# A change to a kernel

A Trainium2 kernel in Tile for eight cores. Each change is traced through the code before it is run; then its result is given, and at the end why.

## The inputs

From the reference program:

~~~python
kernel_name = 'mk_conv_attn_hybrid_d2_conv_nchw256_r4_436eb7'
~~~

The reference program's inputs, by name, type and shape, before any split over the cores:

~~~text
x: bfloat16 [16, 64, 16, 16]
L0_conv_W1: bfloat16 [64, 64]
L0_conv_b1: bfloat16 [64]
L0_conv_Wl: bfloat16 [9, 256, 128]
L0_conv_bl: bfloat16 [9, 128]
L0_conv_Wr: bfloat16 [9, 256, 128]
L0_conv_Wf: bfloat16 [128, 256]
L0_conv_bf: bfloat16 [256]
L0_conv_W2: bfloat16 [64, 64]
L0_conv_b2: bfloat16 [64]
L1_attn_W_in: bfloat16 [64, 256]
L1_attn_b_in: bfloat16 [256]
L1_attn_W_conv: bfloat16 [128, 128]
L1_attn_b_conv: bfloat16 [128]
L1_attn_A_log: bfloat16 [128, 16]
L1_attn_W_bc: bfloat16 [128, 32]
L1_attn_b_bc: bfloat16 [32]
L1_attn_W_dt: bfloat16 [128, 128]
L1_attn_b_dt: bfloat16 [128]
L1_attn_W_out: bfloat16 [128, 64]
L1_attn_b_out: bfloat16 [64]
L1_ffn_Wr: bfloat16 [64, 8]
L1_ffn_br: bfloat16 [8]
L1_ffn_ln_g: bfloat16 [8, 64]
L1_ffn_ln_b: bfloat16 [8, 64]
L1_ffn_W1: bfloat16 [8, 64, 256]
L1_ffn_b1: bfloat16 [8, 256]
L1_ffn_W2: bfloat16 [8, 256, 64]
L1_ffn_b2: bfloat16 [8, 64]
~~~

## The kernel

This version passes the check below. Parts that the changes do not touch are left out, as marked.

~~~python
import contextlib
import ml_dtypes
import numpy as np
import concourse.bass as bass
import concourse.tile as tile
from concourse import mybir
F = mybir.ActivationFunctionType
A = mybir.AluOpType
BF = mybir.dt.bfloat16
F32 = mybir.dt.float32
EDGES = [("A", "B"), ("B", "A"), ("A", "C"), ("C", "A"), ("B", "C"), ("C", "B"), ("A", "A"), ("B", "B"), ("C", "C")]
NODES = {"A": (0, 32), "B": (32, 48), "C": (48, 64)}
TYPES = "ABC"
def input_shard_spec():
    return {"x": (("core_a", "core_b", "hbm"), None, None, None)}
def const_tables():
    eye = np.eye(128, dtype=np.float32)
    M = np.zeros((128, 134), np.float32)
    mask = np.zeros((128, 134), np.float32)
    ind9 = np.zeros((128, 128), np.float32)
    for b in range(2):
        M[np.arange(64), 64 * b + np.arange(64)] = 1
# ... lines 23 to 37 left out
    diag8 = np.tile(np.eye(8, dtype=np.float32).reshape(1, 64), (128, 1))
    S = np.zeros((128, 16, 8, 16), np.float32)
# ... lines 40 to 56 left out
def kernel(tc, ins, outs):
# ... lines 58 to 68 left out
    ):
        def mm(dt=F32):
            return pmm.tile([128, 512], dt, name="mm")
        def big():
            return pbig.tile([128, 2, 256], F32, name="big")
        def W(shape, name, dt=BF):
            return wp.tile(shape, dt, name=name)
# ... lines 76 to 127 left out
        R = W([128, 2, 72], "R")
# ... lines 129 to 175 left out
        S = c3[:].rearrange("p (g m) -> p g m", g=16)
        junk = py.tile([128, 512], F32, name="yp")
        def warm(n, cols=512):
            for _ in range(n):
                nc.tensor.matmul(junk[:, 0:cols], wz[:, 0:128], wz[:, 0:cols], start=True, stop=True)
# ... lines 181 to 200 left out
        po = py.tile([128, 512], F32, name="yp")
# ... lines 202 to 235 left out
        for i, (src, dst) in enumerate(EDGES):
            lo, hi = NODES[dst]
            m = 128 + 2 * TYPES.index(src)
            for j in range(2):
                nc.tensor.matmul(
                    ov[:, :, lo:hi], wl[:, i, j, :],
                    hf[:, j, m : m + 2].unsqueeze(2).broadcast_to([128, 2, hi - lo]),
                    start=False, stop=(i == 8 and j == 1),
                )
        pw2 = mm(BF)
        nc.tensor.transpose(pw2[:, 0:128], w2bd[:], ident)
        w2T = W([128, 128], "w2T")
        nc.vector.tensor_copy(w2T[:], pw2[:, 0:128])
        orl = W([128, 128], "orl")
        nc.scalar.activation(orl[:], po[:, 0:128], F.Relu, scale=1.0 / 3)
        pT2 = mm(BF)
        nc.tensor.transpose(pT2[:, 0:128], win[:, 0:128], ident)
        winT = W([128, 128], "winT")
# ... lines 254 to 257 left out
        w2c = W([128, 128], "w2c")
        nc.scalar.copy(w2c[:], pw2c[:, 0:128])
        of = W([128, 256], "of")
        nc.vector.tensor_copy(of[:], pf[:, 0, :])
        b2bc = b2col[:, 0:1].broadcast_to([128, 256])
        nc.tensor.matmul(pxcv, cent, x[:], start=True, stop=False)
        nc.tensor.matmul(pxcv, cent, b2bc, start=False, stop=False)
        nc.tensor.matmul(pxcv, w2c[:], of[:], start=False, stop=True)
        pT = mm(BF)
        nc.tensor.transpose(pT[:, 0:32], vec[:], ident[0:32, 0:32])
        vt = W([128, 32], "vt", F32)
# ... lines 269 to 274 left out
        for b in range(2):
            r = slice(64 * b, 64 * b + 64)
            nc.vector.tensor_copy(wfu[r, b, :], pwf[r, 0:128])
            nc.gpsimd.tensor_copy(wing[r, b, :], win[r, 128:256])
        sq = W([128, 256], "sq")
        nc.scalar.activation(sq[:], pxcv, F.Square)
# ... lines 281 to 285 left out
        nc.vector.tensor_add(bfu[:, 0:1], pwf[:, 128:129], vt[:, 18:19])
        nc.vector.tensor_scalar(bfu[:, 1:2], bfu[:, 0:1], -1.0, None, A.mult)
        warm(1)
        pvv = big()
# ... lines 290 to 293 left out
        lr = W([128, 2, 256], "lr", F32)
        nc.scalar.activation(lr[:, 0, :], pvv[:, 0, :], F.Ln, bias=epsb[:])
        nc.scalar.activation(lr[:, 0, :], lr[:, 0, :], F.Exp, scale=-0.5)
        nc.tensor.matmul(pvv[:, 1, :], bd, sq[:], start=True, stop=True)
        tch = W([128, 256], "tch")
        pt = py.tile([128, 512], F32, name="yp")
# ... lines 300 to 304 left out
        wbr = W([128, 2, 8, 16], "wbr")
        nc.gpsimd.tensor_copy(wbr[:], wbc[:].rearrange("p (k n) -> p k n", k=2).unsqueeze(2).broadcast_to([128, 2, 8, 16]))
        w1a = W([128, 8, 256], "w1a")
        nc.gpsimd.memset(w1a[64:128], 0.0)
        xas = [W([128, 256], f"xa{b}") for b in range(2)]
        for b in range(2):
            nc.gpsimd.memset(xas[b][64:128, :], 0.0)
            nc.gpsimd.memset(xas[b][64:65, :], 1.0)
        nvt = W([128, 32], "nvt", F32)
        xc = W([128, 2, 256], "xc")
# ... lines 315 to 323 left out
        def sigmoid(src, nbias, shape, name):
            e = sp.tile(shape, F32, name=name)
            nc.scalar.activation(e[:], src, F.Exp, bias=nbias, scale=-1.0)
            nc.scalar.activation(e[:], e[:], F.Ln, bias=1.0)
            nc.scalar.activation(e[:], e[:], F.Exp, scale=-1.0)
            return e
        def front_a(b):
            if b == 0:
                z = W([128, 256], "z0", F32)
                nc.vector.tensor_mul(z[:], pz0[:, 0, :], lr[:, 0, :])
            else:
                pz = big()
                nc.tensor.matmul(pz[:, 0, :], wfu[:, b, :], xl[:], start=True, stop=True)
                z = pz[:, 0, :]
            e = sigmoid(z[:] if b == 0 else z, bfu[:, 1:2], [128, 256], "sg")
            yield
            nc.vector.scalar_tensor_tensor(xc[:, b, :], z[:] if b == 0 else z, bfu[:, 0:1], e[:], A.add, A.mult)
        def front_b(b):
            pdt, pbc = big(), big()
            nc.tensor.matmul(pdt[:, 0, :], wdt[:], xc[:, b, :], start=True, stop=True)
            if b == 0:
                pdt2 = py.tile([128, 512], F32, name="yp")
# ... lines 346 to 348 left out
            e2 = sp.tile([128, 256], F32, name="sp")
            nc.scalar.activation(e2[:], pdt[:, 0, :], F.Exp, bias=vt[:, 19:20])
            nc.scalar.activation(e2[:], e2[:], F.Ln, bias=1.0)
            m30 = sp.tile([128, 256], F32, name="m30")
            if b == 0:
                for k in range(2):
                    nc.scalar.activation(bcs[b][k][:], pbc[:, k, :], F.Identity, bias=vt[:, 20 + k : 21 + k])
                nc.scalar.copy(tch[:], pt[:, 0:256])
                nc.vector.tensor_scalar(m30[:], pdt2[:, 0:256], vt[:, 19:20], 30.0, A.add, A.max)
                nc.vector.memset(dt[:, b, 0:1], 1e30)
                nc.vector.tensor_tensor(dt[:, b, 1:256], e2[:, 1:256], m30[:, 1:256], A.min)
                nc.vector.scalar_tensor_tensor(u[:, b, 0:1], e2[:, 0:1], m30[:, 0:1], xc[:, b, 0:1], A.min, A.mult)
                nc.vector.tensor_mul(u[:, b, 1:256], dt[:, b, 1:256], xc[:, b, 1:256])
            else:
                nc.scalar.activation(m30[:], pdt[:, 0, :], F.Relu, bias=b30[:])
                for k in range(2):
                    nc.scalar.activation(bcs[b][k][:], pbc[:, k, :], F.Identity, bias=vt[:, 20 + k : 21 + k])
                yield
                nc.vector.scalar_tensor_tensor(dt[:, b, :], m30[:], 30.0, e2[:], A.add, A.min)
                yield
                nc.vector.tensor_mul(u[:, b, :], dt[:, b, :], xc[:, b, :])
            for gi in range(4 if b == 0 else 0, 16):
                nc.sync.dma_start(out=uss[b][:, gi, :], in_=u[8 * gi : 8 * gi + 8, b, :].unsqueeze(1).broadcast_to([8, 16, 256]))
            if b == 1:
                yield
                nc.vector.memset(dt[:, b, 0:1], 1e30)
        def gates_a():
            pgt = big()
            for b in range(2):
                nc.tensor.matmul(pgt[:, b, :], wing[:, b, :], xl[:], start=True, stop=True)
            e = sigmoid(pgt[:], nvt[:, 17:18], [128, 2, 256], "sgg")
            yield
            nc.vector.scalar_tensor_tensor(gate[:], pgt[:], vt[:, 17:18], e[:], A.add, A.mult)
        def prep_a():
            pl = mm(BF)
            nc.tensor.transpose(pl[0:64, 0:16], lgb[:], ident[0:16, 0:16])
            nc.vector.tensor_scalar(lgbT[:, 0:8], pl[0:64, 0:8], (1.0 + 1e-5) ** -0.5, None, A.mult)
            nc.vector.tensor_copy(lgbT[:, 8:16], pl[0:64, 8:16])
            nc.vector.tensor_scalar(nvt[:], vt[:], -1.0, None, A.mult)
            nc.vector.tensor_scalar(aneg[:], aneg[:], -1.0, None, A.mult)
            nc.vector.tensor_scalar(b30[:], vt[:, 19:20], -30.0, None, A.add)
        def prep_w1(es):
            for e in es:
                nc.vector.tensor_scalar(w1a[0:64, e, :], w1f[:, e, :], lgbT[:, e : e + 1], None, A.mult)
        def prep_b():
            zb = W([64, 8, 8], "zb")
            nc.gpsimd.tensor_mul(zb[:], diag8[0:64, :].rearrange("p (e k) -> p e k", e=8), lgbT[:, 8:16].unsqueeze(2).broadcast_to([64, 8, 8]))
            pr = mm()
            c64 = cent[0:64, 0:64]
            nc.tensor.matmul(pr[0:64, 0:8], c64, wrt[:], start=True, stop=True)
            nc.tensor.matmul(pr[64:128, 0:8], c64, wrt[:], start=True, stop=True)
            nc.tensor.matmul(pr[:, 8:16], ones[:, 0:128], brr[:], start=True, stop=True)
            pwT = mm(BF)
            nc.tensor.transpose(pwT[0:64, 0:128], wout[:], ident)
            nc.scalar.copy(R[0:64, 0, 64:72], pr[0:64, 0:8])
            nc.scalar.copy(R[64:128, 1, 64:72], pr[64:128, 0:8])
            nc.scalar.copy(brb[:], pr[:, 8:16])
            nc.scalar.copy(woT[:, 0:128], pwT[0:64, 0:128])
            yield
            pbb = mm()
            nc.tensor.matmul(pbb[0:8, 0:256], ident[0:8, 0:8], b1f[:], start=True, stop=False)
            for e in range(8):
                nc.tensor.matmul(pbb[0:8, 0:256], zb[:, e, :], w1f[:, e, :], start=False, stop=(e == 7))
            b1e = W([8, 256], "b1e")
            nc.scalar.copy(b1e[:], pbb[0:8, 0:256])
            nc.sync.dma_start(out=w1a[64:65, :, :], in_=b1e[:])
            yield
            pwo = mm()
            nc.tensor.matmul(pwo[:, 0:8], woT[:, 0:128], R[0:64, 0, 64:72], start=True, stop=True)
            nc.tensor.matmul(pwo[0:1, 8:16], woT[:, 128:129], R[0:64, 0, 64:72], start=True, stop=True)
            nc.scalar.copy(wo[:, 64:72], pwo[:, 0:8])
            nc.scalar.copy(bo[:, 64:72], pwo[0:1, 8:16])
            yield
        mines = [W([128, 256], f"mine{b}") for b in range(2)]
        nc.gpsimd.tensor_copy(R[0:64, 0, 0:64], ident[0:64, 0:64])
        nc.gpsimd.tensor_copy(R[64:128, 1, 0:64], ident[64:128, 64:128])
        nc.gpsimd.tensor_copy(wo[:, 0:64], wout[:])
        yps, a_, bb_ = {}, {}, {}
        fl = lambda t: t[:].rearrange("p k t -> p (k t)")
        four = lambda t: fl(t).rearrange("p (g t) -> p g t", g=4)
        POOL_BB = (3, 6, 8, 12, 14)
        a1 = W([128, 2, 16, 128], "a1", F32)
# ... lines 431 to 434 left out
        def split(s):
            return (s - 8) // 4, 4 * (s % 4)
        def decay(s):
            b, c = divmod(s, 8)
            pa = big()
            for k in (0, 1, 0, 1) if s > 1 else (0, 1):
                nc.tensor.matmul(pa[:, k, :], S[:, 2 * c + k, :], dt[:, b, :], start=True, stop=True)
            if b == 0:
                a_[s] = ap_.tile([128, 2, 256], F32, name="a")
            for k in range(2):
                gi = 2 * c + k
                sc = aneg[:, gi : gi + 1]
                if b == 0:
                    nc.scalar.activation(a_[s][:, k, :], pa[:, k, :], F.Exp, scale=sc)
                else:
                    nc.scalar.activation(a1[:, :, gi, :], pa[:, k, :].rearrange("p (h t) -> p h t", h=2), F.Exp, scale=sc)
        def drive(s):
            b, c = divmod(s, 8)
            bb = cp.tile([128, 2, 256], BF, name="bb", bufs=6)
            eng = nc.gpsimd if s in POOL_BB else nc.vector
            if s < 2:
                brep = bcs[b][0][:].unsqueeze(1).broadcast_to([128, 2, 256])
                pu = mm()[:].rearrange("p (k t) -> p k t", k=2)
                for k in range(2):
                    nc.tensor.matmul(pu[:, k, :], S[:, 2 * c + k, :], u[:, b, :], start=True, stop=True)
                for k in (0, 1) if s == 0 else (slice(0, 2),):
                    nc.vector.tensor_mul(bb[:, k], pu[:, k], brep[:, k])
            elif b == 0:
                brep = bcs[b][0][:].unsqueeze(1).broadcast_to([128, 2, 256])
                eng.tensor_mul(bb[:], uss[b][:, 2 * c : 2 * c + 2, :], brep)
            else:
                h, g0 = split(s)
                brep = bcs[b][0][:, tss[h]].unsqueeze(1).broadcast_to([128, 4, 128])
                eng.tensor_mul(four(bb), uss[b][:, g0 : g0 + 4, tss[h]], brep)
            bb_[s] = bb
        hs = {}
        def scan(s):
            bb = fl(bb_.pop(s))
            op = nc.vector.tensor_tensor_scan
            if s < 8:
                h = cp.tile([128, 2, 256], BF, name="h")
                a = fl(a_.pop(s))
                for r in (slice(0, 256), slice(256, 512)) if s == 0 else (slice(0, 512),):
                    op(fl(h)[:, r], a[:, r], bb[:, r], 0.0, A.mult, A.add)
                hs[s] = h[:]
                return
            half, g0 = split(s)
            h = h1[:, g0 : g0 + 4, :] if half == 0 else four(cp.tile([128, 2, 256], BF, name="h"))
            op(h.rearrange("p g t -> p (g t)"), a1[:, half, g0 : g0 + 4, :].rearrange("p g t -> p (g t)"), bb, 0.0, A.mult, A.add)
            hs[s] = h
        def carry_a():
            nc.gpsimd.tensor_copy(a0[:], a1[:, 1, :, 0])
            nc.gpsimd.memset(a1[:, 1, :, 0], 0.0)
        def carry_b(lo, hi):
            nc.vector.tensor_mul(cy[:, lo:hi], a0[:, lo:hi], h1[:, lo:hi, 127])
        def carry_c(s):
            h, g0 = split(s)
            c0 = four(bb_[s])[:, :, 0]
            nc.vector.tensor_add(c0, c0, cy[:, g0 : g0 + 4])
        hcs = {}
        def read(s):
            b, c = divmod(s, 8)
            hc = cp.tile([128, 2, 256], BF, name="hc", bufs=6)
            eng = nc.vector if s == 15 else nc.gpsimd
            if b == 0:
                eng.tensor_mul(hc[:], hs.pop(s), bcs[b][1][:].unsqueeze(1).broadcast_to([128, 2, 256]))
            else:
                h, g0 = split(s)
                eng.tensor_mul(four(hc), hs.pop(s), bcs[b][1][:, tss[h]].unsqueeze(1).broadcast_to([128, 4, 128]))
            hcs[s] = hc
        def gather(s):
            hc = hcs.pop(s)
            if s < 8:
                key, g0, n, w = 0, 2 * s, 2, 256
                src = hc[:]
            else:
                h, g0 = split(s)
                key, n, w, src = 1 + h, 4, 128, four(hc)
            if g0 == 0:
                yps[key] = py.tile([128, 512], F32, name="yp")
            for k in range(n):
                gi = g0 + k
                nc.tensor.matmul(yps[key][:, 0:w], Ez[:, 120 - 8 * gi : 248 - 8 * gi], src[:, k, :], start=(gi == 0), stop=(gi == 15))
        eps = 1e-5
        eps2 = W([128, 1], "eps2", F32)
        nc.gpsimd.memset(eps2[:], eps * eps / (1.0 + eps))
        mh = W([128, 2], "mh", F32)
        nc.gpsimd.memset(mh[:], -0.5)
        epk = W([128, 2], "epk", F32)
        nc.gpsimd.memset(epk[:, 0:1], eps * eps / (1.0 + eps))
        nc.gpsimd.memset(epk[:, 1:2], eps)
        def warm2(n):
            for _ in range(n):
                t = big()
                nc.tensor.matmul(t[:].rearrange("p k t -> p (k t)"), wz[:, 0:128], wz[:], start=True, stop=True)
        b8 = lambda t: t.unsqueeze(2).broadcast_to([128, 2, 8])
        class Ffn:
            def __init__(self, b):
                self.b, self.r = b, slice(64 * b, 64 * b + 64)
                self.phs, self.hes, self.pyes, self.pes = {}, {}, {}, {}
            def head(self):
                self.p2 = mm()[:, 0:144].rearrange("p (i d) -> p i d", i=2)
                for i in range(2):
                    nc.tensor.matmul(self.p2[:, i, :], tch[:, tss[i]], R[:, self.b, :], start=(i == 0), stop=False)
                    nc.tensor.matmul(self.p2[:, i, :], ones[:, 0:128], bo[:], start=False, stop=False)
            def tokens(self):
                yg = sp.tile([128, 256], BF, name="yg")
                nc.vector.tensor_mul(yg[:], yps[self.b][:, 0:256], gate[:, self.b, :])
                for i in range(2):
                    nc.tensor.matmul(self.p2[:, i, :], yg[:, tss[i]], wo[:], start=False, stop=(i == 1))
            def stats(self):
                s6 = sp.tile([128, 2, 6], F32, name="s6")
                self.mv2 = sp.tile([128, 2, 2], F32, name="mv2")
                for i in range(2):
                    nc.vector.bn_stats(s6[:, i, :], self.p2[:, i, 0:64])
                for i in range(2):
                    nc.vector.bn_aggr(self.mv2[:, i, :], s6[:, i, :])
                self.rs = sp.tile([128, 2, 2], F32, name="rs")
                var = self.mv2[:, :, 1]
                if self.b == 0:
                    nc.scalar.activation(self.rs[:, 0, :], var, F.Ln, bias=eps2[:])
                    nc.scalar.activation(self.rs[:, 1, :], var, F.Ln, bias=epsb[:])
                    nc.scalar.activation(self.rs[:], self.rs[:], F.Exp, scale=-0.5)
                    nc.scalar.preload_act_table_set("gelu_and_others")
                else:
                    vv = sp.tile([128, 2, 2], F32, name="vv")
                    nc.vector.tensor_tensor(vv[:], var.unsqueeze(1).broadcast_to([128, 2, 2]), epk[:].unsqueeze(2).broadcast_to([128, 2, 2]), A.add)
                    for k in range(2):
                        nc.gpsimd.tensor_tensor(self.rs[:, k, :], vv[:, k, :], mh[:], A.pow)
            def prenorm(self):
                self.nmr = sp.tile([128, 2], F32, name="nmr")
                nc.vector.scalar_tensor_tensor(self.nmr[:], self.mv2[:, :, 0], -1.0, self.rs[:, 0, :], A.mult, A.mult)
            def norm(self):
                xt = sp.tile([128, 2, 64], BF, name="xt")
                px = pbig.tile([128, 1024], BF, name="big")
                mv2, rs, p2 = self.mv2, self.rs, self.p2
                xa = xas[self.b]
                nmr = self.nmr
                for i in range(2):
                    if self.b == 0:
                        nc.scalar.activation(xt[:, i, :], p2[:, i, 0:64], F.Identity, bias=nmr[:, i : i + 1], scale=rs[:, 0, i : i + 1])
                    else:
                        nc.vector.tensor_scalar(xt[:, i, :], p2[:, i, 0:64], mv2[:, i, 0:1], rs[:, 0, i : i + 1], A.subtract, A.mult)
                    nc.tensor.transpose(px[0:64, tss[i]], xt[:, i, :], ident)
                self.tb = sp.tile([128, 2, 64], BF, name="tb")
                nc.scalar.copy(self.tb[:], p2[:, :, 0:64])
                if self.b == 0:
                    nc.scalar.copy(xa[0:64, :], px[0:64, 0:256])
                else:
                    nc.vector.tensor_copy(xa[0:64, :], px[0:64, 0:256])
            def route(self):
                self.lg = sp.tile([128, 2, 8], F32, name="lg")
                self.m8 = sp.tile([128, 2, 8], F32, name="m8")
                for i in range(2):
                    nc.vector.scalar_tensor_tensor(self.lg[:, i, :], self.p2[:, i, 64:72], self.rs[:, 1, i : i + 1], brb[:], A.mult, A.add)
                for i in range(2):
                    nc.vector.max(self.m8[:, i, :], self.lg[:, i, :])
                self.df = sp.tile([128, 2], F32, name="df")
                nc.vector.tensor_sub(self.df[:], self.m8[:, :, 0], self.m8[:, :, 1])
                self.wt = sp.tile([128, 2, 8], F32, name="wt")
                self.wa = sp.tile([128, 2, 8], F32, name="wa")
                nc.vector.tensor_tensor(self.wa[:], self.lg[:], b8(self.m8[:, :, 1]), A.is_ge)
                nc.vector.tensor_tensor(self.wt[:], self.lg[:], b8(self.m8[:, :, 0]), A.is_ge)
            def tanh(self):
                self.th = sp.tile([128, 2], F32, name="th")
                nc.scalar.activation(self.th[:], self.df[:], F.Tanh, scale=0.5)
            def w2(self):
                self.w2s = sp.tile([128, 2], F32, name="w2s")
                nc.scalar.activation(self.w2s[:], self.th[:], F.Copy, bias=0.5, scale=-0.5)
            def weights(self):
                wt, wa = self.wt, self.wa
                self.wtb = wtb = sp.tile([128, 2, 8], BF, name="wtb")
                self.wT = sp.tile([8, 256], BF, name="wT")
                nc.vector.tensor_mul(wa[:], wa[:], b8(self.w2s[:]))
                nc.vector.tensor_mul(wt[:], wt[:], b8(self.th[:]))
                nc.vector.tensor_add(wtb[:], wt[:], wa[:])
                nc.vector.tensor_add(wt[:], wt[:], wa[:])
            def weights_t(self):
                pwt = pbig.tile([128, 1024], BF, name="big") if self.b == 0 else pmm.tile([128, 1024], BF, name="mm")
                for i in range(2):
                    nc.tensor.transpose(pwt[0:8, tss[i]], self.wtb[:, i, :], ident)
                (nc.scalar.copy if self.b == 0 else nc.vector.tensor_copy)(self.wT[:], pwt[0:8, 0:256])
            def hidden(self, e):
                self.phs[e] = big()
                for j in (0, 1):
                    nc.tensor.matmul(self.phs[e][:, j, :], w1a[:, e, :].rearrange("p (f j) -> p j f", j=2)[:, j, :], xas[self.b][:], start=True, stop=True)
            def residual(self):
                self.pfin = mm()
                for i in range(2):
                    nc.tensor.matmul(self.pfin[self.r, tss[i]], self.tb[:, i, :], ident, start=(i == 0), stop=False)
            def gelu(self, e):
                self.hes[e] = cp.tile([128, 2, 256], BF, name="he", bufs=6)
                nc.scalar.activation(self.hes[e][:], self.phs.pop(e)[:], F.Gelu)
            def down(self, es, k):
                y = self.pyes[k] = py.tile([128, 2, 2, 64], F32, name="yp")
                for n, e in enumerate(es):
                    he = self.hes.pop(e)
                    for i in range(2):
                        for j in range(2):
                            nc.tensor.matmul(y[:, i, n, :], he[:, j, tss[i]], w2f[:, e, j, :], start=(n == 0 and i == 0 and j == 0), stop=(e == es[-1] and i == 1 and j == 1))
                    yield
            def weigh(self, es, k):
                n, e = len(es), es[0]
                self.pes[k] = cp.tile([128, 2, 2, 64], BF, name="pe", bufs=5)
                nc.vector.tensor_mul(self.pes[k][:, :, 0:n, :], self.pyes.pop(k)[:, :, 0:n, :], self.wt[:, :, e : e + n].unsqueeze(3).broadcast_to([128, 2, n, 64]))
            def total(self, es, k, last=False):
                pe = self.pes.pop(k)
                for i in range(2):
                    for m in range(len(es)):
                        nc.tensor.matmul(self.pfin[self.r, tss[i]], pe[:, i, m, :], ident, start=False, stop=(last and i == 1 and m == len(es) - 1))
            def bias(self):
                nc.tensor.matmul(self.pfin[self.r, 0:256], b2f[:], self.wT[:], start=False, stop=False)
            def done(self):
                (nc.vector.tensor_copy if self.b == 0 else nc.scalar.copy)(mines[self.b][self.r, :], self.pfin[self.r, 0:256])
        class Half:
            def __init__(self, h):
                self.h, self.t = h, tss[h]
                self.phs, self.hes, self.pyes, self.pes = {}, {}, {}, {}
            def tokens(self):
                if self.h == 0:
                    sh["p2"] = mm()
                p2 = self.p2 = sh["p2"][:, 72 * self.h : 72 * self.h + 72]
                nc.tensor.matmul(p2, tch[:, self.t], R[:, 1, :], start=True, stop=False)
                nc.tensor.matmul(p2, ones[:, 0:128], bo[:], start=False, stop=False)
                yg = sp.tile([128, 128], BF, name="ygh")
                nc.vector.tensor_mul(yg[:], yps[1 + self.h][:, 0:128], gate[:, 1, self.t])
                nc.tensor.matmul(p2, yg[:], wo[:], start=False, stop=True)
            def stats(self):
                s6 = sp.tile([128, 6], F32, name="s6h")
                self.mv2 = sp.tile([128, 2], F32, name="mv2h")
                nc.vector.bn_stats(s6[:], self.p2[:, 0:64])
                nc.vector.bn_aggr(self.mv2[:], s6[:])
                self.rs = sp.tile([128, 2], F32, name="rsh")
                vv = sp.tile([128, 2], F32, name="vvh")
                nc.vector.tensor_tensor(vv[:], self.mv2[:, 1:2].broadcast_to([128, 2]), epk[:], A.add)
                nc.gpsimd.tensor_tensor(self.rs[:], vv[:], mh[:], A.pow)
            def norm(self):
                xt = sp.tile([128, 64], BF, name="xth")
                px = pbig.tile([128, 1024], BF, name="big")
                nc.vector.tensor_scalar(xt[:], self.p2[:, 0:64], self.mv2[:, 0:1], self.rs[:, 0:1], A.subtract, A.mult)
                nc.tensor.transpose(px[0:64, 0:128], xt[:], ident)
                (nc.scalar.copy if self.h == 0 else nc.vector.tensor_copy)(xas[1][0:64, self.t], px[0:64, 0:128])
            def keep(self):
                self.tb = sp.tile([128, 64], BF, name="tbh")
                nc.scalar.copy(self.tb[:], self.p2[:, 0:64])
            def route(self):
                lg = sp.tile([128, 8], F32, name="lgh")
                m8 = sp.tile([128, 8], F32, name="m8h")
                nc.vector.scalar_tensor_tensor(lg[:], self.p2[:, 64:72], self.rs[:, 1:2], brb[:], A.mult, A.add)
                nc.vector.max(m8[:], lg[:])
                self.df = sp.tile([128, 1], F32, name="dfh")
                nc.vector.tensor_sub(self.df[:], m8[:, 0:1], m8[:, 1:2])
                self.wt = sp.tile([128, 8], F32, name="wth")
                self.wa = sp.tile([128, 8], F32, name="wah")
                nc.vector.tensor_scalar(self.wa[:], lg[:], m8[:, 1:2], None, A.is_ge)
                nc.vector.tensor_scalar(self.wt[:], lg[:], m8[:, 0:1], None, A.is_ge)
            def tanh(self):
                self.th = sp.tile([128, 1], F32, name="thh")
                nc.scalar.activation(self.th[:], self.df[:], F.Tanh, scale=0.5)
            def weights(self):
                w2s = sp.tile([128, 1], F32, name="w2h")
                nc.vector.tensor_scalar(w2s[:], self.th[:], -0.5, 0.5, A.mult, A.add)
                nc.vector.tensor_scalar(self.wa[:], self.wa[:], w2s[:], None, A.mult)
                nc.vector.scalar_tensor_tensor(self.wt[:], self.wt[:], self.th[:], self.wa[:], A.mult, A.add)
                self.wtb = sp.tile([128, 8], BF, name="wtbh")
                nc.vector.tensor_copy(self.wtb[:], self.wt[:])
            def hidden(self, p):
                t = self.phs[p] = big()
                for n in range(2):
                    for j in range(2):
                        nc.tensor.matmul(t[:, n, tss[j]], w1a[:, 2 * p + n, :].rearrange("p (f j) -> p j f", j=2)[:, j, :], xas[1][:, self.t], start=True, stop=True)
            def gelu(self, p):
                self.hes[p] = cp.tile([128, 2, 256], BF, name="he", bufs=6)
                nc.scalar.activation(self.hes[p][:], self.phs.pop(p)[:], F.Gelu)
            def down(self, ps, p):
                if p == ps[0]:
                    self.pyes[ps] = py.tile([128, 8, 64], F32, name="yp")
                y, he = self.pyes[ps], self.hes.pop(p)
                for n in range(2):
                    for j in range(2):
                        nc.tensor.matmul(y[:, 2 * (p - ps[0]) + n, :], he[:, n, tss[j]], w2f[:, 2 * p + n, j, :], start=(p == ps[0] and n == 0 and j == 0), stop=(p == ps[-1] and n == 1 and j == 1))
            def weigh(self, ps):
                n, e = 2 * len(ps), 2 * ps[0]
                self.pes[ps] = cp.tile([128, 4, 64], BF, name="peh", bufs=5)
                nc.vector.tensor_mul(self.pes[ps][:, 0:n, :], self.pyes.pop(ps)[:, 0:n, :], self.wt[:, e : e + n].unsqueeze(2).broadcast_to([128, n, 64]))
            def residual(self):
                if self.h == 0:
                    sh["pfin"] = mm()
                nc.tensor.matmul(sh["pfin"][64:128, self.t], self.tb[:], ident, start=(self.h == 0), stop=False)
            def total(self, ps, last=False):
                pe = self.pes.pop(ps)
                n = 2 * len(ps)
                for m in range(n):
                    nc.tensor.matmul(sh["pfin"][64:128, self.t], pe[:, m, :], ident, start=False, stop=(last and m == n - 1))
        sh = {}
        def warm3(n):
            for _ in range(n):
                nc.tensor.matmul(sh["p2"][:, 256:512], wz[:, 0:128], wz[:, 0:256], start=True, stop=True)
        def bias1(halves):
            pwt = pmm.tile([128, 1024], BF, name="mm")
            for f in halves:
                nc.tensor.transpose(pwt[0:8, f.t], f.wtb[:], ident)
            wT = sp.tile([8, 256], BF, name="wT")
            nc.vector.tensor_copy(wT[:], pwt[0:8, 0:256])
            nc.tensor.matmul(sh["pfin"][64:128, 0:256], b2f[:], wT[:], start=False, stop=False)
        def finish(gn):
            for _ in gn:
                pass
        fa = [front_a(0), front_a(1)]
        fb = [front_b(0), front_b(1)]
        ga, pb = gates_a(), prep_b()
        next(fa[0])
        prep_a()
        nc.scalar.activation(lr[:, 1, :], pvv[:, 1, :], F.Ln, bias=epsb[:])
        nc.scalar.activation(lr[:, 1, :], lr[:, 1, :], F.Exp, scale=-0.5)
        nc.gpsimd.tensor_mul(xl[:], xcb[:], lr[:, 1, :])
        next(pb)
        warm(4)
        prep_w1(range(0, 3))
        finish(fa[0])
        prep_w1(range(3, 8))
        finish(fb[0])
        warm(2)
        decay(0)
        drive(0)
        decay(1)
        next(fa[1])
        warm(2)
        scan(0)
        drive(1)
        decay(2)
        f0, fh = Ffn(0), [Half(0), Half(1)]
        p, q_ = fh
        def fill(s):
            if s == 0:
                finish(fa[1])
                decay(3)
                next(pb)
            elif s == 1:
                next(fb[1])
                decay(4)
                next(pb)
            elif s == 2:
                next(fb[1])
                decay(5)
            elif s == 3:
                finish(fb[1])
                decay(6)
            elif s == 4:
                decay(7)
                next(ga)
            elif s == 5:
                decay(8)
            elif s == 6:
                decay(9)
                decay(10)
                finish(ga)
            elif s in (7, 8):
                decay(2 * s - 3)
                decay(2 * s - 2)
            elif s == 9:
                decay(15)
                carry_a()
                f0.head()
                drive(10)
                f0.tokens()
                drive(11)
            elif s == 10:
                f0.prenorm()
                f0.route()
                carry_b(0, 12)
                warm2(10)
                f0.norm()
                carry_c(12)
                f0.hidden(0)
                f0.hidden(1)
                f0.residual()
                f0.gelu(0)
                f0.tanh()
                f0.w2()
                f0.hidden(2)
            elif s == 11:
                carry_b(12, 16)
                carry_c(13)
                drive(15)
                f0.gelu(1)
                f0.hidden(3)
                d0 = f0.down((0, 1), 0)
                next(d0)
                next(d0)
                f0.gelu(2)
                gather(10)
                gather(11)
            elif s == 12:
                carry_c(14)
                f0.hidden(4)
                f0.gelu(3)
                f0.hidden(5)
                d0 = f0.down((2, 3), 1)
                next(d0)
                next(d0)
                f0.gelu(4)
                f0.hidden(6)
                f0.gelu(5)
                f0.hidden(7)
                f0.gelu(6)
                f0.gelu(7)
        for s in range(16):
            if 0 < s < 8 and 2 < s + 1 < 8 and s + 1 not in POOL_BB:
                drive(s + 1)
            if s == 0:
                drive(2)
            elif s == 3:
                next(fb[1])
            elif s == 9:
                drive(9)
                drive(13)
            if s == 14:
                p.tokens()
                carry_c(15)
            if s == 15:
                p.stats()
            if s == 10:
                f0.stats()
            if s:
                scan(s)
            if s + 2 in POOL_BB:
                drive(s + 2)
            read(s)
            if s >= 9 and s not in (12, 13):
                gather(s - 2)
            fill(s)
            if 2 <= s < 9:
                gather(s - 2)
            if s == 9:
                warm2(2)
        warm3(4)
        gather(14)
        warm3(2)
        gather(15)
        pairs = [(0, 1), (2, 3), (4, 5), (6, 7)]
        p.norm()
        q_.tokens()
        p.keep()
        f0.weights()
        p.hidden(0)
        p.hidden(1)
        p.gelu(0)
        f0.weigh(pairs[0], 0)
        f0.weights_t()
        p.gelu(1)
        finish(f0.down(pairs[2], 2))
        q_.stats()
        f0.total(pairs[0], 0)
        p.hidden(2)
        p.gelu(2)
        p.route()
        q_.norm()
        p.tanh()
        p.hidden(3)
        p.gelu(3)
        q_.hidden(0)
        q_.keep()
        f0.weigh(pairs[1], 1)
        finish(f0.down(pairs[3], 3))
        f0.total(pairs[1], 1)
        f0.bias()
        q_.hidden(1)
        q_.gelu(0)
        f0.weigh(pairs[2], 2)
        q_.route()
        q_.tanh()
        f0.weigh(pairs[3], 3)
        f0.total(pairs[2], 2)
        q_.hidden(2)
        q_.gelu(1)
        p.weights()
        q_.weights()
        f0.total(pairs[3], 3, True)
        f0.done()
        L, H, H2, H3 = (0, 1), (2, 3), (2,), (3,)
        p.residual()
        p.down(L, 0)
        p.down(L, 1)
        q_.residual()
        q_.hidden(3)
        q_.gelu(2)
        p.weigh(L)
        p.down(H, 2)
        p.down(H, 3)
        bias1(fh)
        q_.gelu(3)
        p.weigh(H)
        p.total(L)
        q_.down(L, 0)
        q_.down(L, 1)
        p.total(H)
        q_.weigh(L)
        q_.down(H2, 2)
        q_.total(L)
        q_.weigh(H2)
        q_.down(H3, 3)
        q_.total(H2)
        q_.weigh(H3)
        q_.total(H3, True)
        nc.scalar.copy(mines[1][64:128, :], sh["pfin"][64:128, 0:256])
        ordered.close()
        every = [W([128, 8, 256], f"every{b}") for b in range(2)]
        ov = out[:].rearrange("(r b) c h w -> b c r (h w)", r=8)
        for b in range(2):
            r = slice(64 * b, 64 * b + 64)
            with tc.collective(replica_groups=[list(range(8))], shared_outs=[every[b][r]], sems=1) as cc:
                (recv,) = cc.sems
                inc = cc.remote_dma_broadcast_einops(every[b][r], mines[b][r, :], remote_sem=recv, repeat="R p f -> S p R f")
                cc.wait_inc(recv, inc, acquire=[every[b][r]])
            nc.sync.dma_start(out=ov[b], in_=every[b][r])
~~~

## The check

Each version is built for the chip and then run in the instruction-level simulator with its race detector on. The run must end, and the outputs must be finite and agree with the reference within bounds. A version can fail by a data race, a semaphore race, a deadlock, NaN or inf, wrong values, a read of memory that it has not written, or a refusal by the build. The simulator fills memory that was never written with NaN and refuses most reads of bytes that still belong to an earlier tile. Tile gives a tile its slot at its first write; tiles of one tag take their slots in the order in which the code first writes them, while other ready work may be reordered; a deadlock over slots is found when the kernel is built.

## Change 1, to the kernel above

~~~diff
--- before.py
+++ after.py
@@ -605,15 +605,15 @@
                 wt, wa = self.wt, self.wa
                 self.wtb = wtb = sp.tile([128, 2, 8], BF, name="wtb")
                 self.wT = sp.tile([8, 256], BF, name="wT")
-                nc.vector.tensor_mul(wa[:], wa[:], b8(self.w2s[:]))
-                nc.vector.tensor_mul(wt[:], wt[:], b8(self.th[:]))
-                nc.vector.tensor_add(wtb[:], wt[:], wa[:])
-                nc.vector.tensor_add(wt[:], wt[:], wa[:])
+                nc.gpsimd.tensor_mul(wa[:], wa[:], b8(self.w2s[:]))
+                nc.gpsimd.tensor_mul(wt[:], wt[:], b8(self.th[:]))
+                nc.gpsimd.tensor_add(wt[:], wt[:], wa[:])
+                nc.gpsimd.tensor_copy(wtb[:], wt[:])
             def weights_t(self):
                 pwt = pbig.tile([128, 1024], BF, name="big") if self.b == 0 else pmm.tile([128, 1024], BF, name="mm")
                 for i in range(2):
                     nc.tensor.transpose(pwt[0:8, tss[i]], self.wtb[:, i, :], ident)
-                (nc.scalar.copy if self.b == 0 else nc.vector.tensor_copy)(self.wT[:], pwt[0:8, 0:256])
+                nc.vector.tensor_copy(self.wT[:], pwt[0:8, 0:256])
             def hidden(self, e):
                 self.phs[e] = big()
                 for j in (0, 1):
@@ -623,7 +623,7 @@
                 for i in range(2):
                     nc.tensor.matmul(self.pfin[self.r, tss[i]], self.tb[:, i, :], ident, start=(i == 0), stop=False)
             def gelu(self, e):
-                self.hes[e] = cp.tile([128, 2, 256], BF, name="he", bufs=6)
+                self.hes[e] = cp.tile([128, 2, 256], BF, name="he", bufs=14)
                 nc.scalar.activation(self.hes[e][:], self.phs.pop(e)[:], F.Gelu)
             def down(self, es, k):
                 y = self.pyes[k] = py.tile([128, 2, 2, 64], F32, name="yp")
@@ -663,7 +663,9 @@
                 s6 = sp.tile([128, 6], F32, name="s6h")
                 self.mv2 = sp.tile([128, 2], F32, name="mv2h")
                 nc.vector.bn_stats(s6[:], self.p2[:, 0:64])
+                yield
                 nc.vector.bn_aggr(self.mv2[:], s6[:])
+                yield
                 self.rs = sp.tile([128, 2], F32, name="rsh")
                 vv = sp.tile([128, 2], F32, name="vvh")
                 nc.vector.tensor_tensor(vv[:], self.mv2[:, 1:2].broadcast_to([128, 2]), epk[:], A.add)
@@ -673,6 +675,7 @@
                 px = pbig.tile([128, 1024], BF, name="big")
                 nc.vector.tensor_scalar(xt[:], self.p2[:, 0:64], self.mv2[:, 0:1], self.rs[:, 0:1], A.subtract, A.mult)
                 nc.tensor.transpose(px[0:64, 0:128], xt[:], ident)
+                yield
                 (nc.scalar.copy if self.h == 0 else nc.vector.tensor_copy)(xas[1][0:64, self.t], px[0:64, 0:128])
             def keep(self):
                 self.tb = sp.tile([128, 64], BF, name="tbh")
@@ -693,18 +696,20 @@
                 nc.scalar.activation(self.th[:], self.df[:], F.Tanh, scale=0.5)
             def weights(self):
                 w2s = sp.tile([128, 1], F32, name="w2h")
-                nc.vector.tensor_scalar(w2s[:], self.th[:], -0.5, 0.5, A.mult, A.add)
-                nc.vector.tensor_scalar(self.wa[:], self.wa[:], w2s[:], None, A.mult)
-                nc.vector.scalar_tensor_tensor(self.wt[:], self.wt[:], self.th[:], self.wa[:], A.mult, A.add)
+                g8 = lambda v: v[:].broadcast_to([128, 8])
+                nc.gpsimd.tensor_scalar(w2s[:], self.th[:], -0.5, 0.5, A.mult, A.add)
+                nc.gpsimd.tensor_mul(self.wt[:], self.wt[:], g8(self.th))
+                nc.gpsimd.tensor_mul(self.wa[:], self.wa[:], g8(w2s))
+                nc.gpsimd.tensor_add(self.wt[:], self.wt[:], self.wa[:])
                 self.wtb = sp.tile([128, 8], BF, name="wtbh")
-                nc.vector.tensor_copy(self.wtb[:], self.wt[:])
+                nc.gpsimd.tensor_copy(self.wtb[:], self.wt[:])
             def hidden(self, p):
                 t = self.phs[p] = big()
                 for n in range(2):
                     for j in range(2):
                         nc.tensor.matmul(t[:, n, tss[j]], w1a[:, 2 * p + n, :].rearrange("p (f j) -> p j f", j=2)[:, j, :], xas[1][:, self.t], start=True, stop=True)
             def gelu(self, p):
-                self.hes[p] = cp.tile([128, 2, 256], BF, name="he", bufs=6)
+                self.hes[p] = cp.tile([128, 2, 256], BF, name="he", bufs=14)
                 nc.scalar.activation(self.hes[p][:], self.phs.pop(p)[:], F.Gelu)
             def down(self, ps, p):
                 if p == ps[0]:
@@ -715,7 +720,7 @@
                         nc.tensor.matmul(y[:, 2 * (p - ps[0]) + n, :], he[:, n, tss[j]], w2f[:, 2 * p + n, j, :], start=(p == ps[0] and n == 0 and j == 0), stop=(p == ps[-1] and n == 1 and j == 1))
             def weigh(self, ps):
                 n, e = 2 * len(ps), 2 * ps[0]
-                self.pes[ps] = cp.tile([128, 4, 64], BF, name="peh", bufs=5)
+                self.pes[ps] = cp.tile([128, 4, 64], BF, name="peh", bufs=8)
                 nc.vector.tensor_mul(self.pes[ps][:, 0:n, :], self.pyes.pop(ps)[:, 0:n, :], self.wt[:, e : e + n].unsqueeze(2).broadcast_to([128, n, 64]))
             def residual(self):
                 if self.h == 0:
@@ -816,7 +821,6 @@
             elif s == 11:
                 carry_b(12, 16)
                 carry_c(13)
-                drive(15)
                 f0.gelu(1)
                 f0.hidden(3)
                 d0 = f0.down((0, 1), 0)
@@ -826,7 +830,6 @@
                 gather(10)
                 gather(11)
             elif s == 12:
-                carry_c(14)
                 f0.hidden(4)
                 f0.gelu(3)
                 f0.hidden(5)
@@ -851,16 +854,23 @@
                 drive(13)
             if s == 14:
                 p.tokens()
+                carry_c(14)
+            if s == 15:
+                ps = p.stats()
+                next(ps)
+                drive(15)
+                next(ps)
                 carry_c(15)
-            if s == 15:
-                p.stats()
+                finish(ps)
             if s == 10:
                 f0.stats()
             if s:
                 scan(s)
-            if s + 2 in POOL_BB:
+            if s + 2 in POOL_BB and s != 12:
                 drive(s + 2)
             read(s)
+            if s == 10:
+                drive(14)
             if s >= 9 and s not in (12, 13):
                 gather(s - 2)
             fill(s)
@@ -873,66 +883,68 @@
         warm3(2)
         gather(15)
         pairs = [(0, 1), (2, 3), (4, 5), (6, 7)]
-        p.norm()
+        finish(p.norm())
         q_.tokens()
+        f0.weights()
         p.keep()
-        f0.weights()
         p.hidden(0)
         p.hidden(1)
         p.gelu(0)
+        p.gelu(1)
+        finish(q_.stats())
+        p.hidden(2)
+        p.hidden(3)
+        p.route()
+        p.gelu(2)
+        p.tanh()
+        p.gelu(3)
+        nb = q_.norm()
+        next(nb)
         f0.weigh(pairs[0], 0)
-        f0.weights_t()
-        p.gelu(1)
+        finish(nb)
+        p.weights()
+        q_.hidden(0)
+        q_.hidden(1)
         finish(f0.down(pairs[2], 2))
-        q_.stats()
-        f0.total(pairs[0], 0)
-        p.hidden(2)
-        p.gelu(2)
-        p.route()
-        q_.norm()
-        p.tanh()
-        p.hidden(3)
-        p.gelu(3)
-        q_.hidden(0)
         q_.keep()
-        f0.weigh(pairs[1], 1)
-        finish(f0.down(pairs[3], 3))
-        f0.total(pairs[1], 1)
-        f0.bias()
-        q_.hidden(1)
         q_.gelu(0)
-        f0.weigh(pairs[2], 2)
         q_.route()
         q_.tanh()
+        f0.weigh(pairs[1], 1)
+        q_.weights()
+        q_.gelu(1)
+        finish(f0.down(pairs[3], 3))
+        f0.total(pairs[0], 0)
+        f0.weights_t()
+        f0.weigh(pairs[2], 2)
+        f0.bias()
+        f0.total(pairs[1], 1)
         f0.weigh(pairs[3], 3)
-        f0.total(pairs[2], 2)
         q_.hidden(2)
-        q_.gelu(1)
-        p.weights()
-        q_.weights()
-        f0.total(pairs[3], 3, True)
-        f0.done()
         L, H, H2, H3 = (0, 1), (2, 3), (2,), (3,)
-        p.residual()
         p.down(L, 0)
         p.down(L, 1)
-        q_.residual()
+        f0.total(pairs[2], 2)
+        f0.total(pairs[3], 3, True)
+        q_.gelu(2)
         q_.hidden(3)
-        q_.gelu(2)
+        q_.gelu(3)
         p.weigh(L)
+        f0.done()
         p.down(H, 2)
         p.down(H, 3)
-        bias1(fh)
-        q_.gelu(3)
+        p.residual()
+        q_.residual()
+        p.total(L)
         p.weigh(H)
-        p.total(L)
         q_.down(L, 0)
         q_.down(L, 1)
+        bias1(fh)
+        q_.weigh(L)
         p.total(H)
-        q_.weigh(L)
         q_.down(H2, 2)
+        q_.weigh(H2)
         q_.total(L)
-        q_.weigh(H2)
         q_.down(H3, 3)
         q_.total(H2)
         q_.weigh(H3)
~~~

### Trace

1. Hunks in order.
- `Ffn.weights` moves four elementwise ops from Vector to GpSimd; the last becomes a copy fp32 to bf16 into `wtb`.
- `weights_t` evacuates `pwt` with Vector.
- `he` goes from bufs 6 to 14 at both sites, and `peh` from 5 to 8.
- `Half.stats` and `Half.norm` become generators.
- `Half.weights` moves to GpSimd with a new helper `g8`.
- `drive(15)` and `carry_c(14)` leave `fill`; `drive(14)`, `drive(15)`, `carry_c(14)` and `carry_c(15)` get new places in the loop.
- The tail after the scans is reordered (tags `big`, `mm`, `yp`, `he`, `peh`, `sp` tiles).

2. Generator calls. A plain call of a generator would run nothing. The calls on `Half` are `ps = p.stats()` with `next`, `next`, `finish(ps)`; `finish(q_.stats())`; `finish(p.norm())`; and `nb = q_.norm()` with `next(nb)`, `finish(nb)`. All are driven to the end. `f0.stats()` and `f0.norm()` belong to `Ffn`, which contains no yield in those methods. The name `ps` is a parameter inside the `Half` methods, so the outer one does not collide there. `self.rs` is assigned after the second yield, and its first reader, `p.norm`, runs after the loop.

3. Does each `bb` exist, and is it corrected before its scan? Drive order at the end is now 8 (s=6), 9 and 13 (start of s=9), 10 and 11 (`fill(9)`), 12 (s=10), 14 (s=10, after `read(10)`), 15 (s=15). The guard `s != 12` prevents a second `drive(14)`. `carry_c(14)` runs at s=14 before `scan(14)` pops `bb_[14]`. At s=15 the order is `drive(15)`, `carry_c(15)`, `scan(15)`. `split(14)` is (1, 8), so it reads `cy[:, 8:12]`, written by `carry_b(0, 12)` in `fill(10)`. `split(15)` is (1, 12), so it reads `cy[:, 12:16]`, written in `fill(11)`. All adds come after the drive and before the scan, so the values hold.

4. `bb` slots: 6. When 14 is first written, the live ones are 13, 11, 12 and itself, since `scan(9)` and `scan(10)` come earlier; even round-robin places 14 on tile 8's slot, whose last reader is `scan(8)`. Tile 15 would take 9's slot, read last by `scan(9)`. Neither waits on later code.

5. GpSimd operands. `wa`, `wt`, `wtb`, `w2s`, `th` and `wtbh` are `sp` tiles written as SBUF operands, so the Trainium skill's rule that GpSimd cannot touch PSUM ("PSUM — Partial Sum Buffer") is not met. `v[:].broadcast_to([128, 8])` expands a [128,1] tile, legal in shape. Mathematically, `wt*th + wa*(0.5-0.5*th)` is unchanged: the top expert gets 0.5+0.5·th and the second 0.5−0.5·th. The bf16 copy rounds the same fp32 sum. These consecutive ops act on the same partitions, and Tile emits the needed waits, so the Q7 stale-read warning about partitions written by another core has no case here.

6. Weight producers. `f0.th` and `f0.w2s` come from `fill(10)`, before `f0.weights()`. `p.weights()` follows `p.route()` and `p.tanh()`; `q_.weights()` follows `q_.route()` and `q_.tanh()`. Every `weigh` comes after its own `weights`, and `f0.weights_t()` after `f0.weights()`. `f0.bias()` then follows `weights_t`, which fills `self.wT`. None reads an unwritten tile.

7. `big` slots; the count is on a left-out line. Could the new tail need more than the passing code did? The old tail already held two: `p.hidden(0)` and `p.hidden(1)` before `p.gelu(0)`. Now h0 and h1 are read by gelu 0 and 1; h2 and h3 are both live, then gelu 2 and 3; then `px`, read at `finish(nb)` before any new `big`; then q h0 and h1 with gelu 0 and 1; then `pwt`, read at once by Vector; then q h2, gelu 2, h3, gelu 3. The peak is two. In written order each release precedes the next need.

8. `yp` slots. The old code needs three: in `fill(12)`, `yps[1]`, y0 and y1 are live. At s=14 `p.tokens()` reads `yps[1]` before `gather(12)` opens `yps[2]`, so three again. New tail: `q_.tokens` reads `yps[2]`, `weigh(pairs[0])` reads y0, then `down(pairs[2])` opens y2 with y1 live. `weigh(pairs[1])` precedes `down(pairs[3])`. Both remaining f0 weighs precede `p.down(L, 0)`. After that, `p.weigh(L)` precedes `p.down(H, 2)`, `p.weigh(H)` precedes `q_.down(L, 0)`, and each q weigh precedes the next q down. Three are never exceeded.

9. `mm` slots. `f0.pfin` and `sh["p2"]` are live together, as before. The last readers of `sh["p2"]` are `q_.keep()` and `q_.route()`, and of `f0.pfin` it is `f0.done()`. All come before `p.residual()` opens `sh["pfin"]`. `bias1` then adds `pwt`, giving two. No cycle through slots.

10. Accumulation in `sh["pfin"]`. `p.residual` has `start=(self.h == 0)`, clearing the bits of the bank in quadrants 64 to 127; `q_.residual` then overwrites columns whose bits are clear. Every total and `bias1` come after both residuals, so nothing is cleared halfway. The last matmul is `q_.total(H3, True)`, followed by the scalar copy. For `f0.pfin`, the residual is from `fill(10)`, then totals 0, bias, totals 1, 2, 3 (last), then `done`. The p and q rows are partitions 64 to 127, but in separate tiles from f0. The set of addends is complete in each.

11. `sh["p2"]`. `q_.tokens` opens its group with `start=True` after p's group is complete; per "PSUM — Partial Sum Buffer" that clears bits and not data, so later reads by `p.keep` and `p.route` see whole sums. `warm3` writes columns 256 to 511, which nobody reads. Engine collisions on the bank are serialized by Tile.

12. `he` and `peh`. Sixteen `he` tiles pass through 14 slots; the last two, q 2 and q 3, need slots of f0's first experts, consumed in `fill(11)`. `he` pops match: f0 4,5 then 6,7; p 0 to 3; q 0 to 3, each after its gelu. `peh` sees five tiles. `sp` tags of `Half` get at most two tiles; `wth` already had p's and q's alive together before the change, so two slots exist.

13. Space. `he` is 1024 bytes per partition, so 8 more add 8192; `peh` is 512, so 3 more add 1536. That is 9728 bytes. The pool list is partly left out, so no total can be formed; this stays a residual risk.

14. Left-out parts of `decay`, `fill`, `front_b`, `prep_b` and `const_tables` are not changed in what the printed lines use. `xas[1]` columns `tss[0]` and `tss[1]` are written by p and q norm before their own `hidden` calls.

15. Weighing: no fault follows from the printed lines. The riskiest new access is `carry_c(15)` on a just-driven `bb_[15]`, closed by `drive(15)` standing between the two `next(ps)` calls above it. The remaining doubts are SBUF space and the unseen pool counts. The forecast is a pass.

Verdict before the run: it passes the check (chance of passing: 86 in 100).

### Result

The version passed the check.

## Why change 1 passed

A near version deadlocked:

~~~text
concourse.bass_interp.DeadlockException: Deadlock detected!
Tile he_1023 (needed by I-1024, InstActivation from kernel.py::713) is waiting for a slot of tag 'he' (without tag= or offset=, a tile's tag is its name) of pool 'c' (bufs=6); all of that tag's slots are held by he_896, he_901, he_906, he_908, he_991, he_993.
Tile big_1048 (needed by I-1049, InstMatmult from kernel.py::710) is waiting for a slot of tag 'big' (without tag= or offset=, a tile's tag is its name) of pool 'big' (bufs=3); all of that tag's slots are held by big_1003, big_1008, big_1043.
If the tiles on a line above must be live at the same time, raise bufs= for their tag or give some of them another tag.
[cut]
~~~

From that version to this one:

~~~diff
--- before.py
+++ after.py
@@ -624,5 +624,5 @@
                     nc.tensor.matmul(self.pfin[self.r, tss[i]], self.tb[:, i, :], ident, start=(i == 0), stop=False)
             def gelu(self, e):
-                self.hes[e] = cp.tile([128, 2, 256], BF, name="he", bufs=6)
+                self.hes[e] = cp.tile([128, 2, 256], BF, name="he", bufs=14)
                 nc.scalar.activation(self.hes[e][:], self.phs.pop(e)[:], F.Gelu)
             def down(self, es, k):
@@ -710,5 +710,5 @@
                         nc.tensor.matmul(t[:, n, tss[j]], w1a[:, 2 * p + n, :].rearrange("p (f j) -> p j f", j=2)[:, j, :], xas[1][:, self.t], start=True, stop=True)
             def gelu(self, p):
-                self.hes[p] = cp.tile([128, 2, 256], BF, name="he", bufs=6)
+                self.hes[p] = cp.tile([128, 2, 256], BF, name="he", bufs=14)
                 nc.scalar.activation(self.hes[p][:], self.phs.pop(p)[:], F.Gelu)
             def down(self, ps, p):
@@ -721,5 +721,5 @@
             def weigh(self, ps):
                 n, e = 2 * len(ps), 2 * ps[0]
-                self.pes[ps] = cp.tile([128, 4, 64], BF, name="peh", bufs=5)
+                self.pes[ps] = cp.tile([128, 4, 64], BF, name="peh", bufs=8)
                 nc.vector.tensor_mul(self.pes[ps][:, 0:n, :], self.pyes.pop(ps)[:, 0:n, :], self.wt[:, e : e + n].unsqueeze(2).broadcast_to([128, n, 64]))
             def residual(self):
~~~

The place to break was tag `he`. The new tail runs `p.gelu(0)` to `p.gelu(3)` before `finish(f0.down(pairs[2], 2))`, the first reader in the tail that frees a slot of `he`. At that point f0's experts 4 to 7 and p's four tiles are live: eight.

With bufs=6 the message shows all slots held by he_896, he_901, he_906, he_908 (likely f0 4 to 7) and he_991, he_993 (likely p 0 and 1), so he_1023, likely `p.gelu(2)`, waits. That leaves big_1003 and big_1008 unread (likely `p.hidden(2)` and `p.hidden(3)`), and big_1043 is likely `q_.hidden(0)`. With bufs=3, big_1048, likely `q_.hidden(1)`, waits too. The `down` that would free `he` comes behind it on TensorE, closing the cycle (likely; the message is cut).

In this version `bufs=14` on `he` keeps it open. The sixteen tiles need only two reused slots, and f0's first experts are read in `fill(11)`.

The kernel before the change had six slots but put that `down` right after `p.gelu(1)`: exactly six live.

The rule, from the message and the code: tiles live together before their first releasing reader must fit the tag's bufs when that reader comes behind work that waits for all of them.

On a chip. No chip run of this version is shown, and a pass in the simulator leaves that open.

The trace in hindsight. The forecast was right. Step 12 decided it: "Sixteen `he` tiles pass through 14 slots", the last two reusing tiles already consumed in `fill(11)`. It did not count the live peak, eight before `down(pairs[2])`, and step 15 gave the riskiest place to `carry_c(15)` instead. No step that the forecast rests on is false; step 14 speaks of left-out parts of `decay`, `fill` and `prep_b`, but those three functions are printed whole. The other counts hold on recount: two `big` tiles in written order, three `yp`, five `peh`, 9728 added bytes. The `peh` growth was not needed, since five tiles fit five slots. The pass settles the space doubt of step 13, which rested on left-out pools, and the unseen pool counts.

To carry over. When producers are moved ahead of the consumers that free their slots, count the tag's live tiles at the first freeing read against bufs. Check also whether that read sits behind other work that waits on the same producers.
